# A change to a kernel

A Trainium2 kernel in raw Bass. Each change is traced through the code before it is run; then its result is given, and at the end why.

## The inputs

From the reference program:

~~~python
kernel_name = 'mk_xattn_ffn_d4_seqx_r8_213d5e'
~~~

The reference program's inputs, by name, type and shape:

~~~text
x: float32 [32, 64, 128]
ctx_1024: float32 [32, 64, 128]
mask_SxS2_ff0: float32 [64, 64]
L0_xattn_Lx: float32 [16, 128, 64]
L0_xattn_Ly: float32 [16, 128, 64]
L0_xattn_Lo: float32 [1, 16, 1, 64]
L0_xattn_Tx: float32 [16, 128, 64]
L0_xattn_Ty: float32 [16, 128, 64]
L0_xattn_To0: float32 [1, 16, 1, 64]
L0_xattn_To1: float32 [1, 1, 128]
L0_ffn_Wqkv: float32 [6, 128, 3072]
L0_ffn_q_scale: float32 [6, 64]
L0_ffn_k_scale: float32 [6, 64]
L0_ffn_Wo: float32 [6, 1024, 128]
L0_ffn_ln_g: float32 [6, 128]
L0_ffn_ln_b: float32 [6, 128]
L0_ffn_W1: float32 [6, 128, 682]
L0_ffn_b1: float32 [6, 682]
L0_ffn_W2: float32 [6, 341, 128]
L0_ffn_b2: float32 [6, 128]
L1_xattn_w_q: float32 [128, 128]
L1_xattn_b_q: float32 [128]
L1_xattn_w_k: float32 [128, 128]
L1_xattn_b_k: float32 [128]
L1_xattn_w_v: float32 [128, 128]
L1_xattn_b_v: float32 [128]
L1_xattn_w_out: float32 [128, 128]
L1_xattn_b_out: float32 [128]
L1_ffn_weight: float8_e4m3fn [128, 128]
L1_ffn_weight_scale: float32 []
L1_ffn_bias: float32 [128]
L2_xattn_Wq: float32 [128, 128]
L2_xattn_Wk: float32 [128, 128]
L2_xattn_Wv: float32 [128, 128]
L2_xattn_Wo: float32 [128, 128]
L2_xattn_bo: float32 [128]
L2_ffn_Wfc_s: float32 [128, 512]
L2_ffn_bfc_s: float32 [512]
L2_ffn_Wproj_s: float32 [512, 128]
L2_ffn_bproj_s: float32 [128]
L2_ffn_Wr: float32 [128, 8]
L2_ffn_Wfc: float32 [8, 128, 512]
L2_ffn_bfc: float32 [8, 512]
L2_ffn_Wproj: float32 [8, 512, 128]
L2_ffn_bproj: float32 [8, 128]
L3_xattn_Wq: float32 [128, 128]
L3_xattn_bq: float32 [128]
L3_xattn_Wk: float32 [128, 128]
L3_xattn_bk: float32 [128]
L3_xattn_Wv: float32 [128, 128]
L3_xattn_bv: float32 [128]
L3_xattn_Wo: float32 [128, 128]
L3_xattn_bo: float32 [128]
L3_ffn_Wp: float32 [128, 128]
L3_ffn_sim_matrix: float32 [8, 128]
L3_ffn_temperature: float32 []
L3_ffn_W1: float32 [8, 128, 512]
L3_ffn_b1: float32 [8, 512]
L3_ffn_W2: float32 [8, 512, 128]
L3_ffn_b2: float32 [8, 128]
~~~

## The kernel

This version passes the check below. Parts that the changes do not touch are left out, as marked.

~~~python
from contextlib import ExitStack
import numpy as np
import concourse.bass as bass
from concourse import mybir
F32 = mybir.dt.float32
BF16 = mybir.dt.bfloat16
I32 = mybir.dt.int32
ALU = mybir.AluOpType
ACT = mybir.ActivationFunctionType
AX = mybir.AxisListType
P = 128
SEQ = 64
TILES = 16
HEADS, HD = 16, 64
PAIRS = HEADS // 2
DEPTH = 6
# ... lines 17 to 20 left out
PHANTOM = 2
class Names:
    pass
def build(nc, a, out):
    ctx = ExitStack()
    with ctx:
        def sb(name, shape, dt=F32):
            return ctx.enter_context(nc.sbuf_tensor(name, shape, dt))
        def pb(name, shape, dt=F32):
# ... lines 30 to 32 left out
        def sem(name, first=0):
            s = ctx.enter_context(nc.semaphore(name))
            if first:
                primed.append((s, first))
            return s
        k.x = sb("x_all", [P, TILES, P])
        k.y = sb("y_all", [P, TILES, P])
        k.ident = sb("ident", [P, P])
        k.shift = sb("shift", [P, P])
        k.ones = sb("ones", [1, P])
# ... lines 43 to 46 left out
        k.stats = sb("stats", [P, 2, 6])
        k.mv = sb("mv", [P, 2, 2])
        k.rstd = sb("rstd", [P, 2, 1])
        k.normed = sb("normed", [P, 2, P])
# ... lines 51 to 53 left out
        k.v2 = sb("v2", [P, 2, 2, 512])
        k.logit = sb("logit", [P, 2, HEADS, SEQ])
        k.prob = sb("prob", [P, 2, HEADS, SEQ])
        k.probT = sb("probT", [P, PAIRS, P])
        k.oT = sb("oT", [P, PAIRS, P])
        k.top = sb("top", [P, 2, HEADS])
        k.den = sb("den", [P, 2, HEADS])
        k.rden = sb("rden", [P, 2, HEADS])
        k.w0 = pb("w0", [P, 1024])
        k.w1 = pb("w1", [P, 1024])
        k.w2 = pb("w2", [P, 1024])
        k.pt = pb("pt", [P, 512])
        k.py = pb("py", [P, 512])
        k.m_fc = sb("m_fc", [P, 9, 512])
        k.a_ly, k.a_lx, k.a_tx, k.a_ty = (k.m_fc[:, 2 * i:2 * i + 2, :].rearrange("p a n -> p (a n)")
                                          for i in range(4))
        k.a_tx = k.a_tx.rearrange("p (a n) -> p a n", a=2)
        k.a_ty = k.a_ty.rearrange("p (h n) -> p h n", h=PAIRS)
        k.a_lo = sb("a_lo", [P, PAIRS])
        k.a_to0 = sb("a_to0", [P, PAIRS])
        k.a_to1 = sb("a_to1", [1, P])
        k.a_mask = sb("a_mask", [P, SEQ])
# ... lines 76 to 160 left out
        k.xT_psum = sem("xT_psum", PHANTOM)
# ... lines 162 to 164 left out
        k.v_psum = sem("v_psum", PHANTOM)
        k.qT_ready = sem("qT_ready", PHANTOM)
        k.kT_ready = sem("kT_ready", PHANTOM)
        k.v_ready = sem("v_ready", PHANTOM)
        k.s_psum = sem("s_psum", PHANTOM)
        k.masked = sem("masked", PHANTOM)
        k.top_ready = sem("top_ready", PHANTOM)
        k.shifted = sem("shifted", PHANTOM)
        k.exp_ready = sem("exp_ready", PHANTOM)
        k.den_ready = sem("den_ready", PHANTOM)
        k.rden_ready = sem("rden_ready", PHANTOM)
        k.prob_ready = sem("prob_ready", PHANTOM)
        k.pT_psum = sem("pT_psum", PHANTOM)
        k.pT_ready = sem("pT_ready", PHANTOM)
        k.o_psum = sem("o_psum", PHANTOM)
        k.oT_ready = sem("oT_ready", PHANTOM)
        k.y_psum = sem("y_psum", PHANTOM)
        k.updated = sem("updated", PHANTOM)
        k.ctx_loaded = [sem("ctx_even"), sem("ctx_odd")]
        k.norm = Names()
        k.norm.stat = sem("norm_stat", PHANTOM)
        k.norm.mv = sem("norm_mv", PHANTOM)
        k.norm.eps = sem("norm_eps", PHANTOM)
        k.norm.rstd = sem("norm_rstd", PHANTOM)
        k.norm.normed = sem("norm_normed", PHANTOM)
        k.all_stat = sem("all_stat")
        k.all_mv = sem("all_mv")
        k.all_eps = sem("all_eps")
        k.all_rstd = sem("all_rstd")
        k.all_normed = sem("all_normed")
# ... lines 195 to 202 stand in the diff
        k.k_squared = sem("k_squared", B)
        k.q_turned = sem("q_turned", B)
        k.k_turned = sem("k_turned", B)
        k.q_norm2 = sem("q_norm2", B)
        k.k_norm2 = sem("k_norm2", B)
        k.newton_step = sem("newton_step", NEWTON * B)
        k.q_added = sem("q_added", B)
        k.k_added = sem("k_added", B)
        k.q_final = sem("q_final", B)
        k.k_final = sem("k_final", B)
        k.qT_psum = sem("qT_psum", B)
        k.kT_psum = sem("kT_psum", B)
# ... lines 215 to 231 left out
        k.d.xT_psum = sem("small_xT_psum", PHANTOM)
# ... lines 233 to 235 left out
        k.d.v_psum = sem("small_v_psum", PHANTOM)
        k.d.q_ready = sem("small_q_ready", PHANTOM)
        k.d.k8_ready = sem("small_k8_ready", PHANTOM)
        k.d.v_ready = sem("small_v_ready", PHANTOM)
        k.d.s_psum = sem("small_s_psum", PHANTOM)
        k.d.top = sem("small_top", PHANTOM)
        k.d.shifted = sem("small_shifted", PHANTOM)
        k.d.exp = sem("small_exp", PHANTOM)
        k.d.den = sem("small_den", PHANTOM)
        k.d.rden = sem("small_rden", PHANTOM)
        k.d.pT_psum = sem("small_pT_psum", PHANTOM)
        k.d.pT_ready = sem("small_pT_ready", PHANTOM)
        k.d.o_psum = sem("small_o_psum", PHANTOM)
        k.d.rows = sem("small_rows", PHANTOM)
        k.d.o_turned = sem("small_o_turned", PHANTOM)
        k.d.oT_ready = sem("small_oT_ready", PHANTOM)
        k.d.y_psum = sem("small_y_psum", PHANTOM)
        k.d.updated = sem("small_updated", PHANTOM)
# ... lines 254 to 303 left out
        def _(sp):
            sync_program(nc, sp, k, a, out)
        @block.tensor
        def _(pe):
            tensor_program(nc, pe, k)
        @block.scalar
        def _(act):
            scalar_program(nc, act, k)
        @block.vector
        def _(dve):
            vector_program(nc, dve, k)
        @block.gpsimd
        def _(pool):
            for s, first in primed:
                pool.sem_inc(s, first)
            gpsimd_program(nc, pool, k)
def steps(eng, first, step):
    with eng.Fori(1, TILES - 2, 2) as t:
# ... lines 322 to 364 stand in the diff
    eng.wait_ge(k.consts, 5)
    eng.wait_ge(s, value)
def link(dve, k, instruction):
    k.links += 1
    instruction.then_inc(k.vector_link, 1)
    dve.wait_ge(k.vector_link, k.links)
def scores_tensor(pe, k, s):
    for h in range(PAIRS):
        for p in range(2):
            for b in range(2):
                r = slice(64 * p, 64 * p + 64)
                c = slice(64 * b, 64 * b + 64)
# ... lines 377 to 408 stand in the diff
        act.wait_ge(k.k_psum, T + 1)
# ... lines 410 to 449 stand in the diff
    pool.tensor_tensor(flat, flat, k.rden[:, s, :, None].broadcast_to([P, HEADS, SEQ]),
                       ALU.mult).then_inc(k.prob_ready, 1)
def stats_vector(dve, k, n, T, s, rows):
    dve.bn_stats(k.stats[:, s, :], rows).then_inc(n.stat, 1)
    wait_apart(dve, k, n.stat, T + 1)
    dve.bn_aggr(k.mv[:, s, :], k.stats[:, s, :]).then_inc(n.mv, 1)
def normalise_vector(dve, k, n, T, s, rows, to):
    dve.wait_ge(n.rstd, T + 1)
    return dve.tensor_scalar(to, rows, k.mv[:, s, 0:1], k.rstd[:, s, :], ALU.subtract, ALU.mult)
def rstd_gpsimd(pool, k, n, T, s):
    pool.wait_ge(n.mv, T + 1)
    pool.tensor_tensor(k.rstd[:, s, :], k.mv[:, s, 1:2], k.eps[:, 0:1], ALU.add).then_inc(n.eps, 1)
# ... lines 462 to 503 stand in the diff
    dve.wait_ge(k.all_stat, n * TILES)
    for t in range(TILES):
        agg = dve.bn_aggr(k.mv4[:, t, :], k.stats4[:, t, :])
    agg.then_inc(k.all_mv, 1)
    dve.wait_ge(k.all_rstd, n)
    for t in range(TILES):
        last = dve.tensor_scalar(k.y[:, t, :], k.x[:, t, :], k.mv4[:, t, 0:1], k.rstd4[:, t:t + 1],
                                 ALU.subtract, ALU.mult)
    last.then_inc(k.all_normed, 1)
def fresh_gpsimd(pool, k, n):
    pool.wait_ge(k.all_mv, n)
    pool.tensor_tensor(k.rstd4[:, :], k.mv4[:, :, 1], k.eps[:, 0:1].broadcast_to([P, TILES]),
                       ALU.add).then_inc(k.all_eps, 1)
    pool.wait_ge(k.all_eps, n)
    pool.tensor_tensor(k.rstd4[:, :], k.rstd4[:, :], k.power[:, 0:1].broadcast_to([P, TILES]),
                       ALU.pow).then_inc(k.all_rstd, 1)
BEHIND = 3
def local_steps(eng, first, step):
    def single(i):
        step(first + i, i % 2, i, [0 <= i + n < TILES for n in (2, 1, 0, -1, -2, -3)])
    every = [True] * 6
    for i in range(3):
        single(i)
    with eng.Fori(3, TILES - 4, 2) as t:
        step(first + t, 1, t, every)
        step(first + t + 1, 0, t + 1, every)
    for i in range(TILES - 3, TILES + BEHIND):
        single(i)
def local_tensor(pe, k, first):
    def step(T, s, t, has):
        _, after, this, before, before2, before3 = has
        if this:
            pe.wait_ge(k.half_shifted, T + 1)
            if before2:
                pe.wait_ge(k.qT_ready, T - 1)
# ... lines 539 to 611 left out
        if before:
            wait_apart(pe, k, k.kT_ready, T)
            pe.wait_ge(k.qT_ready, T)
# ... lines 615 to 620 left out
            for h in range(PAIRS):
                for p in range(2):
                    for b in range(2):
                        r = slice(64 * p, 64 * p + 64)
                        c = slice(64 * b, 64 * b + 64)
                        mm = pe.matmul(k.w1[c, 512 * p + 64 * h:512 * p + 64 * h + 64], k.qT[r, 1 - s, h, c],
                                       k.kT[r, 1 - s, h, c], start=False, stop=True, skip_group_check=True)
            mm.then_inc(k.s_psum, 1)
    def rows(pairs):
        for h in pairs:
            mm = pe.matmul(k.py[:, 0:P], k.oT[:, h, :], k.b_wo[:, h, :], start=(h == 0), stop=(h == PAIRS - 1))
        return mm
    def turn_y(T, s):
        pe.wait_ge(k.y_copied, T + 1)
        pe.wait_ge(k.half_shifted, T)
        pe.transpose(k.pt[:, 0:P], k.ytile[:, s, :], k.ident[:, :]).then_inc(k.xT_psum, 1)
# ... lines 637 to 639 left out
    local_steps(pe, first, step)
def local_scalar(act, k, first, qfirst):
    def copy_y(T, s, t):
        act.copy(k.ytile[:, s, :], tile(k.y, t)).then_inc(k.y_copied, 1)
    def shift(T, s):
        act.wait_ge(k.xT_psum, T + 1)
        act.copy(k.sT[0:64, s, :], k.pt[0:64, 0:P])
        act.copy(k.sT[64:P, s, :].rearrange("p (b n) -> p b n", b=2)[:, :, 1:SEQ],
                 k.pt[64:P, 0:P].rearrange("p (b n) -> p b n", b=2)[:, :, 0:SEQ - 1]).then_inc(k.half_shifted, 1)
# ... lines 649 to 658 stand in the diff
            act.activation(k.sq[:, 0, :, :], k.w0[:, :], ACT.Square).then_inc(k.q_squared, 1)
        if this:
            act.wait_ge(k.k_psum, T + 1)
            act.wait_ge(k.k_norm2, T)
            act.activation(k.sq[:, 1, :, :], k.w1[:, :], ACT.Square).then_inc(k.k_squared, 1)
        if before:
            act.wait_ge(k.v_psum, T)
            act.copy(k.v2[:, 1 - s, :, :], k.w2[:, :]).then_inc(k.v_ready, 1)
        if before:
            act.wait_ge(k.qT_psum, T)
            act.copy(k.qT[:, 1 - s, :, :], k.w0[:, :]).then_inc(k.qT_ready, 1)
        if before2:
            act.wait_ge(k.pT_psum, T - 1)
            act.copy(k.probT[:, :, :], k.w2[:, :]).then_inc(k.pT_ready, 1)
        if before:
            act.wait_ge(k.kT_psum, T)
            act.copy(k.kT[:, 1 - s, :, :], k.w1[:, :]).then_inc(k.kT_ready, 1)
        if after:
            shift(T + 1, 1 - s)
        if after2:
            copy_y(T + 2, s, t + 2)
        if before2:
            act.wait_ge(k.o_psum, T - 1)
            act.wait_ge(k.y_psum, T - 2)
            act.copy(k.oT[:, :, :], k.w2[:, :]).then_inc(k.oT_ready, 1)
# ... lines 684 to 690 left out
def local_vector(dve, k, first):
    def rotate(T, s, i, w, turned, squared, transposed, added):
        dve.wait_ge(squared, T + 1)
        dve.wait_ge(transposed, T - 1)
        heads = w[:, :].rearrange("p (h d) -> p h d", d=HD)
        dve.tensor_tensor(k.straights[s][:, i, :, :], heads,
                          k.rot[:, 2 * i, None, :].broadcast_to([P, HEADS, HD]), ALU.mult)
        dve.wait_ge(added, T)
        half = HD // 2
        for to, of in ((slice(0, half), slice(half, HD)), (slice(half, HD), slice(0, half))):
            last = dve.tensor_tensor(k.turned[:, i, :, to], heads[:, :, of],
                                     k.rot[:, 2 * i + 1, None, to].broadcast_to([P, HEADS, half]), ALU.mult)
        last.then_inc(turned, 1)
    def reciprocal_norms(T, s):
# ... lines 705 to 711 left out
        dve.tensor_scalar(r.bitcast(I32), m.bitcast(I32), -0.5, float(0x5f3759df), ALU.mult,
                          ALU.add).then_inc(k.newton_step, 1)
        for n in range(3):
            dve.wait_ge(k.newton_step, T * NEWTON + (2 + 3 * n))
            dve.tensor_tensor(u, r, r, ALU.mult).then_inc(k.newton_step, 1)
            dve.wait_ge(k.newton_step, T * NEWTON + (3 + 3 * n))
            dve.scalar_tensor_tensor(out=u, in0=u, scalar=-0.5, in1=m, op0=ALU.mult,
                                     op1=ALU.mult).then_inc(k.newton_step, 1)
            dve.wait_ge(k.newton_step, T * NEWTON + (4 + 3 * n))
            dve.scalar_tensor_tensor(out=r, in0=u, scalar=1.5, in1=r, op0=ALU.add,
                                     op1=ALU.mult).then_inc(k.newton_step, 1)
# ... lines 723 to 746 stand in the diff
            for i, norm2 in enumerate((k.q_norm2, k.k_norm2)):
                dve.tensor_reduce(k.norm2[:, i, :], k.sq[:, i, :, :], AX.X, ALU.add).then_inc(norm2, 1)
            reciprocal_norms(T, s)
        if before3:
            dve.wait_ge(k.y_psum, T - 2)
            dve.tensor_tensor(tile(k.y, t - 3), tile(k.y, t - 3), k.py[:, 0:P], ALU.add).then_inc(k.updated, 1)
    dve.wait_ge(k.b_loaded, B_LOADS * (first - PHANTOM))
# ... lines 754 to 756 left out
    local_steps(dve, first, step)
def local_gpsimd(pool, k, first):
    def norm(T, s, i, added, final):
        pool.wait_ge(added, T + 1)
        pool.tensor_tensor(k.straights[s][:, i, :, :], k.straights[s][:, i, :, :],
                           k.rnorms[:, s, i, :, None].broadcast_to([P, HEADS, HD]), ALU.mult).then_inc(final, 1)
    def add(T, s, i, turned, added):
        pool.wait_ge(turned, T + 1)
        pool.tensor_tensor(k.straights[s][:, i, :, :], k.straights[s][:, i, :, :], k.turned[:, i, :, :],
                           ALU.add).then_inc(added, 1)
    def step(T, s, t, has):
        _, _, this, before, before2, _ = has
        if before:
            pool.wait_ge(k.newton_step, T * NEWTON)
            norm(T - 1, 1 - s, 0, k.q_added, k.q_final)
            norm(T - 1, 1 - s, 1, k.k_added, k.k_final)
        if before2:
            softmax_scale_gpsimd(pool, k, T - 2, s)
        if this:
            add(T, s, 0, k.q_turned, k.q_added)
            add(T, s, 1, k.k_turned, k.k_added)
    local_steps(pool, first, step)
QUADS = TILES // 4
def gated_tensor(pe, k, first, qfirst):
    def front(Q, q, s):
        pe.wait_ge(k.xnT_ready, Q)
        pe.matmul(k.pt[:, 0:256].rearrange("p (j d) -> p j d", j=4), k.shift[:, :], k.y[:, 4 * q:4 * q + 4, 64:P],
                  start=True, stop=True).then_inc(k.sh_psum, 1)
        pe.wait_ge(k.quad_normed, Q + 1)
        pe.wait_ge(k.xs_high, Q + 1)
        for j in range(4):
            mm = pe.transpose(k.pt[:, j * P:(j + 1) * P], k.xs[:, s, j, :], k.ident[:, :])
        mm.then_inc(k.quad_turned, 1)
# ... lines 790 to 814 left out
def gated_scalar(act, k, first, qfirst):
    def front(Q, q, s):
        act.wait_ge(k.quad_turned, Q - 1)
        act.copy(k.xs[:, s, :, 0:64], k.y[:, 4 * q:4 * q + 4, 0:64]).then_inc(k.xs_low, 1)
        act.wait_ge(k.sh_psum, Q + 1)
        act.copy(k.xs[:, s, :, 64:P], k.pt[:, 0:256].rearrange("p (j d) -> p j d", j=4)).then_inc(k.xs_high, 1)
# ... lines 821 to 833 left out
def gated_vector(dve, k, first, qfirst):
    def front(Q, q, s):
        dve.wait_ge(k.xs_low, Q + 1)
        dve.wait_ge(k.xs_high, Q + 1)
        for j in range(4):
            last = dve.bn_stats(k.stats4[:, 4 * s + j, :], k.xs[:, s, j, :])
        last.then_inc(k.quad_stat, 1)
        wait_apart(dve, k, k.quad_stat, Q + 1)
        for j in range(4):
            last = dve.bn_aggr(k.mv4[:, 4 * s + j, :], k.stats4[:, 4 * s + j, :])
        last.then_inc(k.quad_mv, 1)
        dve.wait_ge(k.quad_rstd, Q + 1)
        for j in range(4):
            last = dve.tensor_scalar(k.xs[:, s, j, :], k.xs[:, s, j, :], k.mv4[:, 4 * s + j, 0:1],
                                     k.rstd4[:, 4 * s + j:4 * s + j + 1], ALU.subtract, ALU.mult)
        last.then_inc(k.quad_normed, 1)
        dve.wait_ge(k.quad_turned, Q + 1)
        dve.tensor_scalar(k.xnT[:, s, :], k.pt[:, :], k.c_cols[:, 0:1], k.c_cols[:, 1:2],
                          ALU.mult, ALU.add).then_inc(k.xnT_ready, 1)
    def hidden(Q):
        for c, (at, n) in enumerate(CHUNKS):
            dve.wait_ge(k.gated, 3 * Q + (c + 1))
            dve.wait_ge(k.out_psum, Q)
            dve.scalar_tensor_tensor(out=k.hid[0:n, c, :], in0=(k.w0, k.w1, k.w2)[c][0:n, 512:1024],
                                     scalar=k.c_cols[0:n, 2 + c:3 + c], in1=k.gate[0:n, c, :],
                                     op0=ALU.add, op1=ALU.mult).then_inc(k.hid_ready, 1)
    def output(Q, q):
        dve.wait_ge(k.out_psum, Q + 1)
        rows = k.y[:, 4 * q:4 * q + 4, :].rearrange("p j n -> p (j n)")
        dve.tensor_tensor(rows, rows, k.py[:, :], ALU.add).then_inc(k.y_done, 1)
    dve.wait_ge(k.c_loaded, C_LOADS * (first - PHANTOM))
    front(qfirst, 0, 0)
    for q in range(QUADS):
        if q + 1 < QUADS:
            front(qfirst + (q + 1), q + 1, (q + 1) % 2)
        hidden(qfirst + q)
        output(qfirst + q, q)
def gated_gpsimd(pool, k, first, qfirst):
    for q in range(QUADS):
        Q, s = qfirst + q, q % 2
        r = k.rstd4[:, 4 * s:4 * s + 4]
        pool.wait_ge(k.quad_mv, Q + 1)
# ... lines 876 to 890 stand in the diff
        pe.wait_ge(k.norm.normed, T + (TILES + 1))
        pe.wait_ge(d.v_ready, T)
        pe.transpose(k.pt[:, 0:P], k.normed[:, s, :], k.ident[:, :]).then_inc(d.xT_psum, 1)
        pe.wait_ge(k.ctx_loaded[s], 8 * (T - s - first) + (16 + 128 * (n + 1)))
        if ahead:
            pe.wait_ge(d.oT_ready, T - ahead)
        pe.matmul(k.w0[:, 512:512 + P], k.s_w[:, n, 1, :], k.ctxT[:, s, :], start=True, stop=True).then_inc(d.k_psum, 1)
        pe.wait_ge(d.xT_ready, T + 1)
        if ahead:
            pe.wait_ge(d.rows, T - ahead)
        pe.matmul(k.w0[:, 0:P], k.s_w[:, n, 0, :], k.xT[:, s, :], start=True, stop=True).then_inc(d.q_psum, 1)
# ... lines 902 to 907 left out
    def scores(T, s):
# ... lines 909 to 912 left out
        pe.wait_ge(d.shifted, T)
# ... lines 914 to 918 left out
        mm.then_inc(d.s_psum, 1)
    def turn(T, s):
        pe.wait_ge(d.exp, T + 1)
        pe.wait_ge(d.pT_ready, T)
# ... lines 923 to 925 left out
        mm.then_inc(d.pT_psum, 1)
    def attend(T, s, ahead):
        if not isinstance(T, int):
            pe.to_reg(T + 1 + ahead)
        wait_apart(pe, k, d.pT_ready, T + 1)
        pe.wait_ge(d.q_ready, T + 1 + ahead)
        for h in range(PAIRS):
            for b in range(2):
                mm = pe.matmul(k.w0[64 * b:64 * b + 64, 16 * h:16 * h + 16], k.probT[:, h, 64 * b:64 * b + 64],
                               k.s_v[:, s, b, h, :, :].rearrange("p a d -> p (a d)"), start=True, stop=True)
        mm.then_inc(d.o_psum, 1)
    def rows(T, ahead):
        pe.wait_ge(d.rows, T + 1)
        pe.wait_ge(d.k8_ready, T + 1 + ahead)
        pe.transpose(k.w0[:, 512:512 + P], k.s_rows[:, :], k.ident[:, :]).then_inc(d.o_turned, 1)
        pe.wait_ge(d.oT_ready, T + 1)
        pe.wait_ge(d.updated, T)
        pe.matmul(k.py[:, 0:P], k.s_oT[:, :], k.s_w[:, n, 3, :], start=True, stop=False)
        pe.matmul(k.py[:, 0:P], k.ones[0:1, :], k.s_bo[0:1, n, :], start=False, stop=True).then_inc(d.y_psum, 1)
    def step(T, s, t, has):
        _, after, this, before = has
        if this:
            scores(T, s)
        if before:
            turn(T - 1, 1 - s)
        if after:
            front(T + 1, 1 - s)
        if before:
            attend(T - 1, 1 - s, 2 if after else 1 if this else 0)
        if after:
            values(T + 1, 1 - s)
        if before:
# ... lines 958 to 964 stand in the diff
        act.wait_ge(d.xT_psum, T + 1)
        act.copy(k.xT[:, s, :], k.pt[:, 0:P]).then_inc(d.xT_ready, 1)
        act.wait_ge(d.q_psum, T + 1)
        act.activation(k.s_qT[:, s, :], k.w0[:, 0:P], ACT.Identity, bias=k.s_cols[:, n, 0:1]).then_inc(d.q_ready, 1)
    def values(T, s):
        act.wait_ge(d.v_psum, T + 1)
        for p in range(2):
            last = act.copy(k.s_v[64 * p:64 * p + 64, s, :, :, p, :],
                            k.pt[64 * p:64 * p + 64, 0:P].rearrange("p (b h d) -> p b h d", b=2, d=8))
        last.then_inc(d.v_ready, 1)
    def step(T, s, t, has):
        _, after, this, before = has
        if before:
            act.wait_ge(d.pT_psum, T)
            act.wait_ge(d.o_psum, T - 1)
            act.copy(k.probT[:, :, :], k.w2[:, :]).then_inc(d.pT_ready, 1)
        if after:
            front(T + 1, 1 - s)
        if this:
            act.wait_ge(d.shifted, T + 1)
            act.activation(k.prob[:, s, :, :], k.logit[:, s, :, :], ACT.Exp, scale=scale).then_inc(d.exp, 1)
        if after:
            values(T + 1, 1 - s)
        if before:
            act.wait_ge(d.o_turned, T)
            act.wait_ge(d.y_psum, T - 1)
            act.activation(k.s_oT[:, :], k.w0[:, 512:512 + P], ACT.Identity,
# ... lines 992 to 998 stand in the diff
        stats_vector(dve, k, k.norm, T + TILES, s, tile(k.x, t))
    def normalise(T, s, t):
        dve.wait_ge(d.xT_psum, T - 1)
        normalise_vector(dve, k, k.norm, T + TILES, s, tile(k.x, t), k.normed[:, s, :]).then_inc(k.norm.normed, 1)
    def keys(T, s):
        dve.wait_ge(d.k_psum, T + 1)
        dve.scalar_tensor_tensor(out=k.s_k8[:, s, :, :], in0=k.w0[:, None, 512:512 + P].broadcast_to([P, 8, P]),
                                 scalar=k.s_cols[:, n, 1:2], in1=k.member[:, :, None].broadcast_to([P, 8, P]),
                                 op0=ALU.add, op1=ALU.mult).then_inc(d.k8_ready, 1)
    def step(T, s, t, has):
        after2, after, this, before = has
        if this:
            logits = k.w1[:, :].rearrange("p (h m) -> p h m", m=SEQ)
            dve.wait_ge(d.s_psum, T + 1)
            dve.tensor_reduce(k.top[:, s, :], logits, AX.X, ALU.max).then_inc(d.top, 1)
            dve.wait_ge(d.top, T + 1)
            dve.tensor_tensor(k.logit[:, s, :, :], logits, k.top[:, s, :, None].broadcast_to([P, HEADS, SEQ]),
                              ALU.subtract).then_inc(d.shifted, 1)
        if after2:
            stats(T + 2, s, t + 2)
        if after:
            keys(T + 1, 1 - s)
        if before:
            dve.wait_ge(d.exp, T)
            dve.tensor_reduce(k.den[:, 1 - s, :], k.prob[:, 1 - s, :, :], AX.X, ALU.add).then_inc(d.den, 1)
            dve.wait_ge(d.den, T)
            dve.reciprocal(k.rden[:, 1 - s, :], k.den[:, 1 - s, :]).then_inc(d.rden, 1)
            dve.wait_ge(d.o_psum, T)
            dve.wait_ge(d.rden, T)
            dve.wait_ge(d.o_turned, T - 1)
            dve.tensor_tensor(k.s_rows[:, :].rearrange("p (h d) -> p h d", d=8),
                              k.w0[:, 0:P].rearrange("p (h d) -> p h d", d=8),
                              k.rden[:, 1 - s, :, None].broadcast_to([P, HEADS, 8]), ALU.mult).then_inc(d.rows, 1)
        if after2:
            normalise(T + 2, s, t + 2)
        if before:
            dve.wait_ge(d.y_psum, T)
            dve.tensor_tensor(tile(k.x, t - 1), tile(k.x, t - 1), k.py[:, 0:P], ALU.add).then_inc(d.updated, 1)
    for i in range(2):
# ... lines 1038 to 1044 stand in the diff
        rstd_gpsimd(pool, k, k.norm, T + TILES, s)
    step(first, 0, 0)
    steps(pool, first, step)
def quantise_vector(dve, k):
    q = k.quant
    w = k.s_w[:, 2, :, :]
    dve.tensor_reduce(k.wmax[:, :], w, AX.X, ALU.max, apply_absolute_value=True).then_inc(q.wmax, 1)
    dve.wait_ge(q.turned, 1)
    link(dve, k, dve.tensor_reduce(k.wmaxT[:, :], k.pt[0:4, 0:P], AX.X, ALU.max))
    dve.tensor_scalar(k.wdiag[:, :], k.ident[0:4, 0:4], k.wmaxT[:, 0:1], None, ALU.mult).then_inc(q.diag, 1)
    dve.wait_ge(q.spread, 1)
    link(dve, k, dve.tensor_scalar(k.wstep[:, :], k.pt[:, P:P + 4], 1.0 / 127.0, None, ALU.mult))
    link(dve, k, dve.reciprocal(k.wrstep[:, :], k.wstep[:, :]))
    wide = (lambda c: c[:, :, None].broadcast_to([P, 4, P]))
    link(dve, k, dve.tensor_tensor(w, w, wide(k.wrstep), ALU.mult))
    link(dve, k, dve.tensor_scalar(w, w, 12582912.0, 12582912.0, ALU.add, ALU.subtract))
    link(dve, k, dve.tensor_scalar(w, w, -128.0, 127.0, ALU.max, ALU.min))
    dve.tensor_tensor(w, w, wide(k.wstep), ALU.mult).then_inc(q.done, 1)
def quantise_tensor(pe, k):
    pe.wait_ge(k.quant.wmax, 1)
    pe.transpose(k.pt[0:4, 0:P], k.wmax[:, :], k.ident[:, :]).then_inc(k.quant.turned, 1)
# ... lines 1066 to 1068 left out
def fp8_weight_vector(dve, k):
# ... lines 1070 to 1077 left out
    dve.scalar_tensor_tensor(out=k.f_w[:, :], in0=k.f_low[:, :], scalar=1.0, in1=k.f_val[:, :],
                             op0=ALU.add, op1=ALU.mult).then_inc(k.f.weight, 1)
def fp8_vector(dve, k):
# ... lines 1081 to 1096 left out
    for t in range(TILES):
# ... lines 1098 to 1100 left out
        last = dve.scalar_tensor_tensor(out=k.x[:, t, :], in0=w[:, (t % 8) * P:(t % 8 + 1) * P],
# ... lines 1102 to 1109 left out
        mm = pe.transpose(turned[:, t * P:(t + 1) * P], k.f_q[:, t, :], k.ident16[:, :])
# ... lines 1111 to 1116 left out
        mm = pe.matmul(w[:, (t % 8) * P:(t % 8 + 1) * P], k.f_qT[:, t, :], k.f_w[:, :], start=True, stop=True)
# ... lines 1118 to 1156 left out
    bank = (lambda i: k.w2[:, 512 * (i % 2):512 * (i % 2) + 512])
# ... lines 1158 to 1187 left out
        mm = pe.transpose(w[0:ne, (t % 8) * P:(t % 8 + 1) * P], k.m_gate[:, t, 0:ne], k.ident[:, :])
# ... lines 1189 to 1196 left out
        mm = pe.matmul(w[:, (t % 8) * P:(t % 8 + 1) * P], k.m_gateT[0:ne, t * P:(t + 1) * P], k.m_brow[0:ne, :],
                       start=True, stop=True)
# ... lines 1199 to 1234 left out
def gates_vector(dve, k, e, similar):
# ... lines 1236 to 1248 left out
    pairs = [P, TILES, 8, 8]
# ... lines 1250 to 1266 left out
def experts_vector(dve, k, e, ne, similar):
# ... lines 1268 to 1280 left out
    for c in range(2):
        dve.wait_ge(e.bias_psum, c + 1)
        rows = k.x[:, 8 * c:8 * c + 8, :].rearrange("p t n -> p (t n)")
        dve.tensor_tensor(rows, rows, (k.w2, k.w0)[c][:, :], ALU.add).then_inc(e.done, 1)
    dve.wait_ge(e.done, 2)
def experts_gpsimd(pool, k, e, ne, similar):
# ... lines 1287 to 1295 left out
    with pool.Fori(0, QUADS) as q:
        for i in range(ne):
            G = q * ne + (e.first + i)
            rows = k.x[:, bass.ds(q * 4, 4), :]
# ... lines 1300 to 1330 left out
def small_ctx(sp, k, a, n):
    first, ctx = PHANTOM + TILES * n, a["ctxT"]
    before = (k.v_psum, PHANTOM + TILES) if n == 0 else (k.d.v_psum, first)
# ... lines 1334 to 1342 left out
def load_experts(sp, k, a, n, e, ne):
    pairs = [(k.m_fc[:, 0:ne, :], a[f"m{n}_fc"]), (k.m_proj[:, 0:ne, :, :], a[f"m{n}_proj"]),
# ... lines 1345 to 1353 left out
    first = PHANTOM
# ... lines 1355 to 1477 left out
def tables():
    f = np.float32
    half = np.arange(0, HD, 2, dtype=f)
# ... lines 1481 to 1494 left out
def layout(i):
# ... lines 1496 to 1514 left out
    w2 = np.zeros((DEPTH, 3 * P, P), np.float32)
# ... lines 1516 to 1536 left out
    both = (lambda routed, shared: np.concatenate([routed, shared[None]]))
# ... lines 1538 to 1561 left out
~~~

## The check

Each version is built for the chip and then run in the instruction-level simulator with its race detector on. The run must end, and the outputs must be finite and agree with the reference within bounds. A version can fail by a data race, a semaphore race, a deadlock, NaN or inf, wrong values, a read of memory that it has not written, or a refusal by the build. The simulator fills memory that was never written with NaN and refuses most reads of bytes that still belong to an earlier tile. The race detector takes semaphore waits and drains, with what follows from them, as order. Queue order serves between TensorE's matmuls and transposes, except in the row-tile case below; on another engine it does not order a compute instruction's write after an earlier compute instruction's read, whatever the distance. It also counts as data races, when nothing orders them, two engines on one PSUM bank and 32-partition quadrant, reads included; two matmuls from different row tiles of one tiling mode into one bank and quadrant; and two Pool instructions in which different Q7 cores both read or both write the same 16 partitions, the cores being counted from each operand's start partition. A wait on an engine's compute instruction covers its earlier compute instructions. Most reads of SBUF or PSUM bytes last written under another tensor's name are refused, padding included.

## Change 1, to the kernel above

~~~diff
--- before.py
+++ after.py
@@ -195,8 +195,8 @@
         B = PHANTOM + TILES
         k.b_loaded = sem("b_loaded")
         k.rot_ready = sem("rot_ready")
-        k.low_shifted = sem("low_shifted", B)
-        k.low_exp = sem("low_exp", B)
+        k.low_shifted = sem("low_shifted", PHANTOM)
+        k.low_exp = sem("low_exp", PHANTOM)
         k.y_copied = sem("y_copied", B)
         k.half_shifted = sem("half_shifted", B)
         k.q_squared = sem("q_squared", B)
@@ -322,43 +322,86 @@
         step(first + t, 1, t)
         step(first + t + 1, 0, t + 1)
     step(first + (TILES - 1), 1, TILES - 1)
+def short_steps(eng, first, step):
+    def single(i):
+        step(first + i, i % 2, i, [0 <= i + n < TILES for n in (2, 1, 0, -1)])
+    single(0)
+    with eng.Fori(1, TILES - 4, 2) as t:
+        step(first + t, 1, t, [True] * 4)
+        step(first + t + 1, 0, t + 1, [True] * 4)
+    for i in range(TILES - 3, TILES + 1):
+        single(i)
 def tile(ap, t):
     return ap[:, t, :] if isinstance(t, int) else ap[:, bass.ds(t, 1), :].rearrange("p a n -> p (a n)")
 def cross0_tensor(pe, k, first):
-    def front(T, s):
+    def turn_x(T, s):
         pe.wait_ge(k.norm.normed, T + 1)
         pe.wait_ge(k.xT_ready, T)
         pe.transpose(k.pt[:, 0:P], k.normed[:, s, :], k.ident[:, :]).then_inc(k.xT_psum, 1)
+    def front(T, s, before):
         pe.wait_ge(k.xT_ready, T + 1)
-        pe.wait_ge(k.oT_ready, T - 1)
+        if before:
+            pe.wait_ge(k.oT_ready, T - 1)
         for h in range(PAIRS):
             mm = pe.matmul(k.w0[:, h * P:(h + 1) * P], k.a_ly[:, h * P:(h + 1) * P], k.xT[:, s, :],
                            start=True, stop=True)
         mm.then_inc(k.q_psum, 1)
         pe.wait_ge(k.ctx_loaded[s], 8 * (T - s - first) + 16)
         pe.wait_ge(k.masked, T)
+        if before:
+            pe.wait_ge(k.pT_ready, T - 1)
         for h in range(PAIRS):
             mm = pe.matmul(k.w1[:, h * P:(h + 1) * P], k.a_lx[:, h * P:(h + 1) * P], k.ctxT[:, s, :],
                            start=True, stop=True)
         mm.then_inc(k.k_psum, 1)
-        pe.wait_ge(k.pT_ready, T - 1)
         for b in range(2):
             for p in range(2):
                 mm = pe.matmul(k.w2[64 * p:64 * p + 64, 512 * b:512 * b + 512],
                                k.ctxT[:, s, 64 * b:64 * b + 64], k.a_tx[:, p, :], start=True, stop=True)
         mm.then_inc(k.v_psum, 1)
-    def step(T, s, t):
-        front(T, s)
-        attend_tail_tensor(pe, k, T - 1, 1 - s, k.a_ty, k.a_to1, k.qT_ready)
-        wait_apart(pe, k, k.qT_ready, T + 1)
-        pe.wait_ge(k.kT_ready, T + 1)
-        scores_tensor(pe, k, s)
-    front(first, 0)
-    pe.wait_ge(k.qT_ready, first + 1)
-    pe.wait_ge(k.kT_ready, first + 1)
-    scores_tensor(pe, k, 0)
-    steps(pe, first, step)
-    attend_tail_tensor(pe, k, first + TILES - 1, 1, k.a_ty, k.a_to1, k.qT_ready, ahead=0)
+    def rows(pairs):
+        for h in pairs:
+            mm = pe.matmul(k.py[:, 0:P], k.oT[:, h, :], k.a_ty[:, h, :], start=(h == 0), stop=False)
+        return mm
+    def step(T, s, t, has):
+        after2, after, this, before = has
+        if this:
+            wait_apart(pe, k, k.qT_ready, T + 1)
+            pe.wait_ge(k.kT_ready, T + 1)
+            scores_tensor(pe, k, s)
+        if after:
+            front(T + 1, 1 - s, before)
+        if before:
+            pe.wait_ge(k.oT_ready, T)
+            pe.wait_ge(k.updated, T - 1)
+            rows(range(PAIRS // 2))
+        if this:
+            pe.wait_ge(k.prob_ready, T + 1)
+            pe.wait_ge(k.v_ready, T + 2 if after else T + 1)
+            for h in range(PAIRS):
+                mm = pe.transpose(k.w2[:, h * P:(h + 1) * P],
+                                  k.prob[:, s, 2 * h:2 * h + 2, :].rearrange("p a m -> p (a m)"), k.ident[:, :])
+            mm.then_inc(k.pT_psum, 1)
+            wait_apart(pe, k, k.pT_ready, T + 1)
+            pe.wait_ge(k.qT_ready, T + 2 if after else T + 1)
+            for n in range(PAIRS):
+                for p in range(2):
+                    h = (n + 4 * p) % PAIRS
+                    for b in range(2):
+                        r = slice(64 * p, 64 * p + 64)
+                        mm = pe.matmul(k.w0[r, h * P + 64 * b:h * P + 64 * b + 64],
+                                       k.v2[r, s, b, 64 * h:64 * h + 64], k.probT[r, h, 64 * b:64 * b + 64],
+                                       start=True, stop=True)
+            mm.then_inc(k.o_psum, 1)
+        if after2:
+            turn_x(T + 2, s)
+        if before:
+            rows(range(PAIRS // 2, PAIRS))
+            pe.matmul(k.py[:, 0:P], k.ones[0:1, :], k.a_to1[0:1, :], start=False, stop=True).then_inc(k.y_psum, 1)
+    turn_x(first, 0)
+    turn_x(first + 1, 1)
+    front(first, 0, False)
+    short_steps(pe, first, step)
 def wait_apart(eng, k, s, value):
     if not isinstance(value, int):
         eng.to_reg(value)
@@ -377,32 +420,8 @@
                 mm = pe.matmul(k.w1[c, 512 * p + 64 * h:512 * p + 64 * h + 64], k.qT[r, s, h, c],
                                k.kT[r, s, h, c], start=True, stop=True)
     mm.then_inc(k.s_psum, 1)
-def attend_tail_tensor(pe, k, T, s, w_out, b_out, w0_free, ahead=1):
-    pe.wait_ge(k.prob_ready, T + 1)
-    pe.wait_ge(k.v_ready, T + 1 + ahead)
-    for h in range(PAIRS):
-        mm = pe.transpose(k.w2[:, h * P:(h + 1) * P], k.prob[:, s, 2 * h:2 * h + 2, :].rearrange("p a m -> p (a m)"), k.ident[:, :])
-    mm.then_inc(k.pT_psum, 1)
-    wait_apart(pe, k, k.pT_ready, T + 1)
-    pe.wait_ge(w0_free, T + 1 + ahead)
-    for n in range(PAIRS):
-        for p in range(2):
-            h = (n + 4 * p) % PAIRS
-            for b in range(2):
-                r = slice(64 * p, 64 * p + 64)
-                mm = pe.matmul(k.w0[r, h * P + 64 * b:h * P + 64 * b + 64], k.v2[r, s, b, 64 * h:64 * h + 64],
-                               k.probT[r, h, 64 * b:64 * b + 64], start=True, stop=True)
-    mm.then_inc(k.o_psum, 1)
-    pe.wait_ge(k.oT_ready, T + 1)
-    pe.wait_ge(k.updated, T)
-    for h in range(PAIRS):
-        mm = pe.matmul(k.py[:, 0:P], k.oT[:, h, :], w_out[:, h, :],
-                       start=(h == 0), stop=(b_out is None and h == PAIRS - 1))
-    if b_out is not None:
-        mm = pe.matmul(k.py[:, 0:P], k.ones[0:1, :], b_out[0:1, :], start=False, stop=True)
-    mm.then_inc(k.y_psum, 1)
 def cross0_scalar(act, k, first):
-    def front(T, s):
+    def turned_x(T, s):
         act.wait_ge(k.xT_psum, T + 1)
         act.copy(k.xT[:, s, :], k.pt[:, 0:P]).then_inc(k.xT_ready, 1)
     def fill(T, s):
@@ -410,40 +429,43 @@
         act.copy(k.kT[:, s, :, :], k.w1[:, :]).then_inc(k.kT_ready, 1)
         act.wait_ge(k.v_psum, T + 1)
         act.copy(k.v2[:, s, :, :], k.w2[:, :]).then_inc(k.v_ready, 1)
-    def step(T, s, t):
-        front(T, s)
-        exp_scalar(act, k, T - 1, 1 - s, 0.125)
-        fill(T, s)
-        probT_scalar(act, k, T - 1)
-    front(first, 0)
+    def step(T, s, t, has):
+        after2, after, this, _ = has
+        if this:
+            exp_scalar(act, k, T, s, 0.125)
+        if after:
+            fill(T + 1, 1 - s)
+        if this:
+            act.wait_ge(k.pT_psum, T + 1)
+            act.wait_ge(k.o_psum, T)
+            act.copy(k.probT[:, :, :], k.w2[:, :]).then_inc(k.pT_ready, 1)
+        if after2:
+            turned_x(T + 2, s)
+    turned_x(first, 0)
+    turned_x(first + 1, 1)
     fill(first, 0)
-    steps(act, first, step)
-    exp_scalar(act, k, first + TILES - 1, 1, 0.125)
-    probT_scalar(act, k, first + TILES - 1)
+    short_steps(act, first, step)
+HALVES = [slice(0, HEADS // 2), slice(HEADS // 2, HEADS)]
 def exp_scalar(act, k, T, s, scale):
-    act.wait_ge(k.shifted, T + 1)
-    act.activation(k.prob[:, s, :, :], k.logit[:, s, :, :], ACT.Exp, scale=scale).then_inc(k.exp_ready, 1)
-def probT_scalar(act, k, T):
-    act.wait_ge(k.pT_psum, T + 1)
-    act.wait_ge(k.o_psum, T)
-    act.copy(k.probT[:, :, :], k.w2[:, :]).then_inc(k.pT_ready, 1)
-def softmax_shift_vector(dve, k, T, s, mask):
-    dve.wait_ge(k.s_psum, T + 1)
-    flat = k.logit[:, s, :, :]
-    dve.tensor_tensor(flat.rearrange("p (h a) m -> p a h m", a=2),
-                      k.w1[:, :].rearrange("p (a h m) -> p a h m", a=2, m=SEQ),
-                      mask[:, None, None, :].broadcast_to([P, 2, PAIRS, SEQ]), ALU.add).then_inc(k.masked, 1)
-    dve.wait_ge(k.masked, T + 1)
-    dve.tensor_reduce(k.top[:, s, :], flat, AX.X, ALU.max).then_inc(k.top_ready, 1)
+    for heads, shifted, ready in zip(HALVES, (k.low_shifted, k.shifted), (k.low_exp, k.exp_ready)):
+        act.wait_ge(shifted, T + 1)
+        act.activation(k.prob[:, s, heads, :], k.logit[:, s, heads, :], ACT.Exp, scale=scale).then_inc(ready, 1)
+def softmax_shift_vector(dve, k, T, s, logits):
+    dve.tensor_reduce(by_pair(k.top[:, s, :]), logits, AX.X, ALU.max).then_inc(k.top_ready, 1)
     dve.wait_ge(k.top_ready, T + 1)
-    dve.tensor_tensor(flat, flat, k.top[:, s, :, None].broadcast_to([P, HEADS, SEQ]),
-                      ALU.subtract).then_inc(k.shifted, 1)
+    for i, (heads, shifted) in enumerate(zip(HALVES, (k.low_shifted, k.shifted))):
+        dve.tensor_tensor(by_pair(k.logit[:, s, heads, :]), logits[:, 4 * i:4 * i + 4, :, :],
+                          by_pair(k.top[:, s, heads])[:, :, :, None].broadcast_to([P, PAIRS // 2, 2, SEQ]),
+                          ALU.subtract).then_inc(shifted, 1)
 def softmax_sum_vector(dve, k, T, s):
-    dve.wait_ge(k.exp_ready, T + 1)
-    dve.tensor_reduce(k.den[:, s, :], k.prob[:, s, :, :], AX.X,
-                      ALU.add).then_inc(k.den_ready, 1)
+    for heads, ready in zip(HALVES, (k.low_exp, k.exp_ready)):
+        dve.wait_ge(ready, T + 1)
+        last = dve.tensor_reduce(k.den[:, s, heads], k.prob[:, s, heads, :], AX.X, ALU.add)
+    last.then_inc(k.den_ready, 1)
     dve.wait_ge(k.den_ready, T + 1)
     dve.reciprocal(k.rden[:, s, :], k.den[:, s, :]).then_inc(k.rden_ready, 1)
+def by_pair(ap):
+    return ap.rearrange("p (h a) m -> p h a m" if len(ap.shape) == 3 else "p (h a) -> p h a", a=2)
 def softmax_scale_gpsimd(pool, k, T, s):
     pool.wait_ge(k.rden_ready, T + 1)
     flat = k.prob[:, s, :, :]
@@ -462,42 +484,56 @@
     pool.wait_ge(n.eps, T + 1)
     pool.tensor_tensor(k.rstd[:, s, :], k.rstd[:, s, :], k.power[:, 0:1], ALU.pow).then_inc(n.rstd, 1)
 def cross0_vector(dve, k, first):
-    def norm(T, s, t):
-        rows = tile(k.x, t)
-        stats_vector(dve, k, k.norm, T, s, rows)
-        dve.wait_ge(k.xT_psum, T - 1)
-        normalise_vector(dve, k, k.norm, T, s, rows, k.normed[:, s, :]).then_inc(k.norm.normed, 1)
+    def stats(T, s, t):
+        stats_vector(dve, k, k.norm, T, s, tile(k.x, t))
+    def normalise(T, s, t, before):
+        if before:
+            dve.wait_ge(k.xT_psum, T - 1)
+        normalise_vector(dve, k, k.norm, T, s, tile(k.x, t), k.normed[:, s, :]).then_inc(k.norm.normed, 1)
     def q_bias(T, s):
         dve.wait_ge(k.q_psum, T + 1)
         dve.tensor_tensor(k.qT[:, s, :, :], k.w0[:, :].rearrange("p (h n) -> p h n", n=P),
                           k.a_lo[:, :, None].broadcast_to([P, PAIRS, P]), ALU.add).then_inc(k.qT_ready, 1)
-    def tail(T, t):
-        dve.wait_ge(k.o_psum, T + 1)
-        dve.wait_ge(k.y_psum, T)
-        dve.tensor_tensor(k.oT[:, :, :], k.w0[:, :].rearrange("p (h n) -> p h n", n=P),
-                          k.a_to0[:, :, None].broadcast_to([P, PAIRS, P]), ALU.add).then_inc(k.oT_ready, 1)
-        dve.wait_ge(k.y_psum, T + 1)
-        dve.tensor_tensor(tile(k.x, t), tile(k.x, t), k.py[:, 0:P], ALU.add).then_inc(k.updated, 1)
-    def step(T, s, t):
-        norm(T, s, t)
-        softmax_shift_vector(dve, k, T - 1, 1 - s, k.a_mask)
-        q_bias(T, s)
-        softmax_sum_vector(dve, k, T - 1, 1 - s)
-        tail(T - 1, t - 1)
-    norm(first, 0, 0)
+    def step(T, s, t, has):
+        after2, after, this, before = has
+        if this:
+            dve.wait_ge(k.s_psum, T + 1)
+            logits = by_pair(k.logit[:, s, :, :])
+            dve.tensor_tensor(logits.rearrange("p h a m -> p a h m"),
+                              k.w1[:, :].rearrange("p (a h m) -> p a h m", a=2, m=SEQ),
+                              k.a_mask[:, None, None, :].broadcast_to([P, 2, PAIRS, SEQ]), ALU.add).then_inc(k.masked, 1)
+            dve.wait_ge(k.masked, T + 1)
+            softmax_shift_vector(dve, k, T, s, logits)
+            softmax_sum_vector(dve, k, T, s)
+        if after2:
+            stats(T + 2, s, t + 2)
+        if after:
+            q_bias(T + 1, 1 - s)
+        if after2:
+            normalise(T + 2, s, t + 2, True)
+        if this:
+            dve.wait_ge(k.o_psum, T + 1)
+            dve.wait_ge(k.y_psum, T)
+            dve.tensor_tensor(k.oT[:, :, :], k.w0[:, :].rearrange("p (h n) -> p h n", n=P),
+                              k.a_to0[:, :, None].broadcast_to([P, PAIRS, P]), ALU.add).then_inc(k.oT_ready, 1)
+        if before:
+            dve.wait_ge(k.y_psum, T)
+            dve.tensor_tensor(tile(k.x, t - 1), tile(k.x, t - 1), k.py[:, 0:P], ALU.add).then_inc(k.updated, 1)
+    for i in range(2):
+        stats(first + i, i, i)
+        normalise(first + i, i, i, False)
     q_bias(first, 0)
-    steps(dve, first, step)
-    last = first + TILES - 1
-    softmax_shift_vector(dve, k, last, 1, k.a_mask)
-    softmax_sum_vector(dve, k, last, 1)
-    tail(last, TILES - 1)
+    short_steps(dve, first, step)
 def cross0_gpsimd(pool, k, first):
-    def step(T, s, t):
-        rstd_gpsimd(pool, k, k.norm, T, s)
-        softmax_scale_gpsimd(pool, k, T - 1, 1 - s)
+    def step(T, s, t, has):
+        after2, _, this, _ = has
+        if this:
+            softmax_scale_gpsimd(pool, k, T, s)
+        if after2:
+            rstd_gpsimd(pool, k, k.norm, T + 2, s)
     rstd_gpsimd(pool, k, k.norm, first, 0)
-    steps(pool, first, step)
-    softmax_scale_gpsimd(pool, k, first + TILES - 1, 1)
+    rstd_gpsimd(pool, k, k.norm, first + 1, 1)
+    short_steps(pool, first, step)
 def fresh_vector(dve, k, n):
     with dve.Fori(0, TILES) as t:
         dve.bn_stats(tile(k.stats4, t), tile(k.x, t)).then_inc(k.all_stat, 1)
@@ -649,10 +685,7 @@
     def step(T, s, t, has):
         after2, after, this, before, before2, _ = has
         if before2:
-            for half, (shifted, ready) in enumerate(((k.low_shifted, k.low_exp), (k.shifted, k.exp_ready))):
-                heads = slice(8 * half, 8 * half + 8)
-                act.wait_ge(shifted, T - 1)
-                act.activation(k.prob[:, s, heads, :], k.logit[:, s, heads, :], ACT.Exp, scale=8.0).then_inc(ready, 1)
+            exp_scalar(act, k, T - 2, s, 8.0)
         if this:
             act.wait_ge(k.q_psum, T + 1)
             act.wait_ge(k.q_norm2, T)
@@ -723,24 +756,9 @@
     def step(T, s, t, has):
         _, _, this, _, before2, before3 = has
         if before2:
-            scores = k.w1[:, :].rearrange("p (a h m) -> p h a m", a=2, m=SEQ)
-            by_pair = (lambda ap: ap.rearrange("p (h a) m -> p h a m", a=2) if len(ap.shape) == 3
-                       else ap.rearrange("p (h a) -> p h a", a=2))
             dve.wait_ge(k.s_psum, T - 1)
-            dve.tensor_reduce(by_pair(k.top[:, s, :]), scores, AX.X, ALU.max).then_inc(k.top_ready, 1)
-            dve.wait_ge(k.top_ready, T - 1)
-            for half, shifted in enumerate((k.low_shifted, k.shifted)):
-                heads, pairs = slice(8 * half, 8 * half + 8), slice(4 * half, 4 * half + 4)
-                dve.tensor_tensor(by_pair(k.logit[:, s, heads, :]), scores[:, pairs, :, :],
-                                  by_pair(k.top[:, s, heads])[:, :, :, None].broadcast_to([P, PAIRS // 2, 2, SEQ]),
-                                  ALU.subtract).then_inc(shifted, 1)
-            for half, ready in enumerate((k.low_exp, k.exp_ready)):
-                heads = slice(8 * half, 8 * half + 8)
-                dve.wait_ge(ready, T - 1)
-                last = dve.tensor_reduce(k.den[:, s, heads], k.prob[:, s, heads, :], AX.X, ALU.add)
-            last.then_inc(k.den_ready, 1)
-            dve.wait_ge(k.den_ready, T - 1)
-            dve.reciprocal(k.rden[:, s, :], k.den[:, s, :]).then_inc(k.rden_ready, 1)
+            softmax_shift_vector(dve, k, T - 2, s, k.w1[:, :].rearrange("p (a h m) -> p h a m", a=2, m=SEQ))
+            softmax_sum_vector(dve, k, T - 2, s)
         if this:
             rotate(T, s, 0, k.w0, k.q_turned, k.q_squared, k.qT_psum, k.q_added)
             rotate(T, s, 1, k.w1, k.k_turned, k.k_squared, k.kT_psum, k.k_added)
@@ -876,15 +894,6 @@
         pool.tensor_tensor(r, k.mv4[:, 4 * s:4 * s + 4, 1], k.eps[:, 0:4], ALU.add).then_inc(k.quad_eps, 1)
         pool.wait_ge(k.quad_eps, Q + 1)
         pool.tensor_tensor(r, r, k.power[:, 0:4], ALU.pow).then_inc(k.quad_rstd, 1)
-def small_steps(eng, first, step):
-    def single(i):
-        step(first + i, i % 2, i, [0 <= i + n < TILES for n in (2, 1, 0, -1)])
-    single(0)
-    with eng.Fori(1, TILES - 4, 2) as t:
-        step(first + t, 1, t, [True] * 4)
-        step(first + t + 1, 0, t + 1, [True] * 4)
-    for i in range(TILES - 3, TILES + 1):
-        single(i)
 def small_tensor(pe, k, n):
     d, first = k.d, PHANTOM + TILES * n
     def front(T, s, ahead=2):
@@ -958,7 +967,7 @@
             rows(T - 1, 2 if after else 1 if this else 0)
     front(first, 0, ahead=0)
     values(first, 0)
-    small_steps(pe, first, step)
+    short_steps(pe, first, step)
 def small_scalar(act, k, n, scale):
     d, first = k.d, PHANTOM + TILES * n
     def front(T, s):
@@ -992,7 +1001,7 @@
                            bias=k.s_cols[:, n, 2:3]).then_inc(d.oT_ready, 1)
     front(first, 0)
     values(first, 0)
-    small_steps(act, first, step)
+    short_steps(act, first, step)
 def small_vector(dve, k, n):
     d, first = k.d, PHANTOM + TILES * n
     def stats(T, s, t):
@@ -1038,7 +1047,7 @@
         stats(first + i, i, i)
         normalise(first + i, i, i)
     keys(first, 0)
-    small_steps(dve, first, step)
+    short_steps(dve, first, step)
 def small_gpsimd(pool, k, n):
     first = PHANTOM + TILES * n
     def step(T, s, t):
~~~

### Trace

1. Hunks in order.
 - Semaphores: `low_shifted` and `low_exp` are primed with PHANTOM (2) instead of B (18).
 - `short_steps` is `small_steps` renamed and moved. Cross0's PE program is restructured: `turn_x` runs two tiles ahead (`k.pt`), and `front` covers w0, w1 and w2 one tile ahead with a flag `before`. `rows` is split in halves on `k.py`; `attend_tail_tensor` is inlined.
 - Cross0's ACT program is reordered: `turned_x` runs for tiles first and first+1, then `fill(first)`, then steps. Exp is split into halves.
 - DVE: shift and sum are shared with local; `by_pair` is added; stats and normalise run two ahead, and x is updated one step later. Pool: scale, then rstd for T+2.
 - Local's ACT and DVE call the shared helpers; the small PE, ACT and DVE programs call `short_steps`.

2. Semaphore bases. Cross0 runs T = 2..17 and now adds one to `low_shifted` and `low_exp` per tile, so each goes 2 → 18. Local used base B = 18 and waits T-1 for tile T-2; `exp_scalar(act, k, T - 2, s, 8.0)` waits (T-2)+1 = T-1. The counts agree, so the new priming fits the new increments.

3. Shapes in `by_pair`. `k.logit[:, s, :, :]` has three dims, giving [P, 8, 2, 64]; "p h a m -> p a h m" gives [P, 2, 8, 64], matching the w1 view and the mask broadcast. `k.top[:, s, :]` gives [P, 8, 2], matching a max over X. The halves slice pairs 0..3 and 4..7 and heads 0..7 and 8..15. DVE has only one PSUM input in the add, and Pool touches none. These operands are legal.

4. Can the steady-state PE, DVE and Pool waits lock? Middle trip T=5. PE scores need `qT_ready` 6 and `kT_ready` 6, both made in the previous step. PE `front(6)` needs `oT_ready` >= 5 (tile 4, last DVE step), `masked` >= 6 (the DVE add following these scores) and `pT_ready` >= 5 (tile 4). DVE `q_bias(6)` needs `q_psum` 7 from that front. Pool scales after `rden_ready` 6, PE transposes, ACT copies probT, and PE sets `o_psum` 6. DVE's `normalise(7)` needs `xT_psum` >= 6, already met. Then `turn_x(7)`, the second `rows` half and `y_psum` feed `dve.wait_ge(k.y_psum, T)`. The chain runs forward only.

5. Last trips: t=14 has after2 false, t=15 has after false and uses `v_ready, T + 1` and `qT_ready, T + 1` = 18, and t=16 has only `before`: rows wait `oT_ready` >= 18 and `updated` >= 17; DVE then updates tile 15. All counters end at 18, local's base. No missing increment is visible.

6. `k.py` between the two `rows` halves: only h=0 has start=True, and the intervening matmuls write w2, w0 and pt. The Trainium skill's PSUM page says `first_mm` clears one 2 KiB bank's bits on the quadrants written, so these other banks do not disturb py. oT is rewritten by DVE only after `y_psum` >= T, which follows the second half of tile T-1.

7. Now w2 and the V copy. Is ACT's read `act.copy(k.v2[:, s, :, :], k.w2[:, :])` for one tile finished before PE's `front` for the next tile overwrites w2? Middle trip, `front(6)` in step 5: step 4 waited `v_ready` >= T+2 = 6 before the transposes, so tile 5's V copy is done; `pT_ready` >= 5 frees w2 from tile 4's transposes. In the steady state the reuse is ordered.

8. First trip of the same place. PE issues `turn_x(2,0)`, `turn_x(3,1)`, `front(2,0,False)`, then step T=2 with has = [True, True, True, False]. `front(2)` fills w2 and sets `v_psum` 3. Step 2 waits `qT_ready` >= 3 and `kT_ready` >= 3, runs scores, and calls `front(3, 1, False)`. That front's waits are `xT_ready` >= 4, `ctx_loaded[1]` >= 16 and `masked` >= 3; `before` False skips `pT_ready`. It then writes w2 for tile 3. The `v_ready` wait comes only later in the step, as `pe.wait_ge(k.v_ready, T + 2 if after else T + 1)`.

9. Does any of those waits imply ACT's V copy of tile 2? ACT's order is `turned_x(2)`, `turned_x(3)`, then `fill(2)`: kT copy (`kT_ready` 3), `v_psum` wait, v2 copy (`v_ready` 3).
 - `xT_ready` 4 comes from `turned_x(3)`, before `fill(2)`, so it covers nothing of fill. In the earlier version ACT ran `fill(first)` before that copy, so the same wait did cover it.
 - `kT_ready` 3 is the instruction before the V copy.
 - `masked` 3 comes from DVE's mask add, which waits only `s_psum` 3, produced by PE after `kT_ready` 3. Earlier DVE work is stats, normalise and `q_bias(2)`, which rest on Pool and `q_psum`. DVE's first wait on an exp comes after the masked increment.
 - `ctx_loaded[1]` >= 16 is the base value for tile 3's odd slot; its issuing lines are left out, but this first load of the second slot has no printed tie to `v_ready`.

10. The consequence: PE's V matmuls of tile 3 write every partition and both banks of w2 while ACT's copy of tile 2's V from those banks is unordered with them. The Trainium skill's PSUM page says the hardware does not arbitrate between two engines in one bank and quadrant, so software must order them. The detector goes by order, so likely good timing does not excuse it.

11. Remaining places. w0 in `front(3)`: `qT_ready` >= 3 was waited, so q_bias has read it. w1 in `front(3)`: `kT_ready` 3 and `masked` 3 cover both readers. xT[s] rewritten by `turned_x(T+2)` follows `xT_psum`, after the q matmuls on PE. `prob[s]` rewritten by exp follows ACT's earlier `pT_psum` wait. `k.pt` is guarded by `xT_ready` >= T. These close.

12. Weighing: no deadlock, shape or count fault was found. The one open access is w2 on the first overlap, where the moved `turned_x(first + 1, 1)` took away the ordering. It is met in the first cross-attention trip on every schedule the detector judges by waits; the only reservation is the unprinted ctx load. Forecast: a data race between ACT's read and PE's write of w2.

Verdict before the run: it fails with a data race (chance of passing: 8 in 100).

### Result

The version failed with a data race.

~~~text
PsumBankConflict: PSUM bank conflict (core 0): PE WRITE(w2) and the earlier Activation READ(w2) both use PSUM bank 4, partitions 0-31, and nothing orders them: the earlier instruction is Activation instruction #4 and engine PE is only synchronized with Activation instructions through #3.
Prior Instruction I-4293 : ACT TensorCopy wait:S[v_psum]>=3 out=[dt.float32@v2_set:[[2048, 128], [1, 1024]]] in=[dt.float32@w2_set:[[1024, 128], [1, 1024]]]  update:S[v_ready]++1
Current Instruction I-346 :  PE Matmult out=[dt.float32@w2_set:[[1024, 64], [1, 512]]] in=[dt.float32@m_fc_set+2048:[[4608, 128], [1, 512]], dt.float32@ctxT_set+128:[[256, 128], [1, 64]]] start_tensor_calc=True stop_tensor_calc=True tile_size=(128, 64) tile_position=(0, 0) 
~~~

## Trying a fix

Steps 8 to 10 already found this fault. Activation instruction #4 is tile 2's V copy (`v_psum` >= 3, adding one to `v_ready`); PE is synchronized only through #3, its kT copy. `front(3, 1, False)` must wait for `v_ready` >= 3 before its V matmuls write w2.

~~~diff
--- before.py
+++ after.py
@@ -351,4 +351,6 @@
         if before:
             pe.wait_ge(k.pT_ready, T - 1)
+        else:
+            pe.wait_ge(k.v_ready, T)
         for h in range(PAIRS):
             mm = pe.matmul(k.w1[:, h * P:(h + 1) * P], k.a_lx[:, h * P:(h + 1) * P], k.ctxT[:, s, :],
~~~

`front(2)` waits for `v_ready` >= 2, which the priming supplies; `front(3)` waits for 3, after tile 2's V copy. That copy needs only `v_psum` 3, already issued by PE, so no cycle arises. Later fronts keep the order from the preceding step's wait, and no count changes. The remaining risk is a second fault that this early one hid, most likely at the handover to the local layer, whose tensor waits are partly left out. Chance of passing: 86 in 100.

The patched version passed the check.

The pass confirms that one wait in the `else` branch supplies the missing order; the patched version was not run on a chip. It cures the fault and keeps the whole change. Placed before the K matmuls, it also holds tile 3's K matmuls for the V copy, which gives up that possible overlap; directly before the V loop it would leave the K matmuls free of that wait. The feared fault at the handover did not show.

## Why change 1 failed

The rule that decides, one bank and quadrant on two engines needing order, comes from the message; the Trainium skill's PSUM page agrees, saying the hardware neither arbitrates nor stalls. Whether a chip would overlap tile 2's V copy and tile 3's V matmuls was not tried: the scores, mask add and K matmuls stand between, so the copy has likely finished.

The trace in hindsight. Steps 8 and 9 decided it, and they hold. The recounts hold too: `ctx_loaded[1]` is 8 * (3 - 1 - 2) + 16 = 16, and in the loop step 7's `v_ready` 6, waited at T=4, does order w2. The doubt in steps 9 and 12 about the context load rested on left-out lines; the message settles it. The patched version adds nothing to the loop's fronts and passes, which agrees with step 7.

To carry over. When an instruction is moved ahead of another on the same engine, check every wait that covered the other through that order, the first step included, especially where a flag also skips a wait.
